# A change to a kernel

A Trainium2 kernel in raw Bass. Each change is traced through the code before it is run; then its result is given, and at the end why.

## The inputs

The reference program's inputs, by name, type and shape:

~~~text
x: float32 [3125, 128]
src: int32 [53125]
dst: int32 [53125]
edge_type_8: int32 [53125]
edge_weight: float32 [53125]
L1_gnn_W1: float32 [128, 256]
L1_gnn_asrc1: float32 [4, 64]
L1_gnn_adst1: float32 [4, 64]
L1_gnn_b1: float32 [64]
L1_gnn_g1: float32 [64]
L1_gnn_be1: float32 [64]
L1_gnn_W2: float32 [64, 256]
L1_gnn_asrc2: float32 [4, 64]
L1_gnn_adst2: float32 [4, 64]
L1_gnn_b2: float32 [64]
L1_gnn_g2: float32 [64]
L1_gnn_be2: float32 [64]
L1_gnn_Wo: float32 [64, 128]
L1_gnn_bo: float32 [128]
L2_gnn_W: float32 [8, 128, 128]
L2_gnn_W0: float32 [128, 128]
L3_gnn_Wq: float32 [128, 128]
L3_gnn_Wk: float32 [128, 128]
L3_gnn_Wv: float32 [128, 128]
L3_gnn_Wo: float32 [128, 128]
L3_gnn_bo: float32 [128]
L3_gnn_W1: float32 [128, 256]
L3_gnn_b1: float32 [256]
L3_gnn_W2: float32 [256, 128]
L3_gnn_b2: float32 [128]
L3_gnn_bn1_g: float32 [128]
L3_gnn_bn1_b: float32 [128]
L3_gnn_bn2_g: float32 [128]
L3_gnn_bn2_b: float32 [128]
~~~

## The kernel

This version passes the check below. Parts that the changes do not touch are left out, as marked.

~~~python
from contextlib import ExitStack, contextmanager
import numpy as np
import concourse.bass as bass
import concourse.mybir as mybir
P = 128
N = 3125
E = 53125
D = 128
NB = -(-N // P)
NP = NB * P
TAIL = N - (NB - 1) * P
CH = -(-E // P)
# ... lines 13 to 23 left out
HEADS, HID = 4, 64
NREL = 8
# ... lines 26 to 66 left out
        self.nc, self.ctx, self.dram = nc, ctx, dram
# ... lines 68 to 79 left out
def chained(eng, sem, start=0):
    count = [start]
    def then(ins):
        count[0] = count[0] + 1
        ins.then_inc(sem, 1)
        eng.wait_ge(sem, count[0])
    return then
# ... lines 87 to 94 left out
def order_edges(c):
# ... lines 96 to 106 left out
    with ExitStack() as ctx:
# ... lines 108 to 117 left out
        slot_at, first, remaining = (c.sb(ctx, f"ord_{n}", [CK, SLOT_PARTS]) for n in ("slot_at", "first", "remaining"))
# ... lines 119 to 129 left out
        def load(queue, tile, name, loaded, at=0):
# ... lines 131 to 134 left out
        with every_engine(nc) as block:
# ... lines 136 to 149 left out
            def _(act):
# ... lines 151 to 154 left out
                act.dma_start(w1[:, 0:F], d["L1_gnn_W1"]).then_inc(weights, 16)
                for i, n in enumerate(("L1_gnn_asrc1", "L1_gnn_adst1")):
                    act.dma_start(vectors[:, i, :], spread(d[n].rearrange("h f -> (h f)"), F)).then_inc(weights, 16)
# ... lines 158 to 201 left out
            def _(dve):
# ... lines 203 to 236 left out
                v.tensor_scalar(start[:, :], first[:, :], float(P * CH), None, ALU.min).then_inc(starts, 1)
# ... lines 238 to 246 left out
                dve.wait_ge(weights, 48)
# ... lines 248 to 281 left out
def count_bins(c):
    nc, dram = c.nc, c.dram
    with ExitStack() as ctx:
# ... lines 285 to 287 left out
        before = c.sb(ctx, "before", [P, P])
# ... lines 289 to 295 left out
        cleared, loaded, consts, step, totals, sums, blocks, blocks_turned, row_known, listed = (
            c.sem(n) for n in ("cleared", "edges_loaded", "bin_consts", "bin_step", "bin_totals", "bin_sums",
                               "blocks_known", "blocks_turned", "block_row_known", "blocks_listed"))
# ... lines 299 to 302 left out
        with every_engine(nc) as block:
# ... lines 304 to 311 left out
            def load(queue, tile, name):
                EVEN = FULL - FULL % 16
                for lo, hi in ((0, EVEN), (EVEN, FULL)):
                    queue.dma_start(tile[lo:hi, :], dram[name][lo * CH:hi * CH].rearrange("(p j) -> p j", j=CH)).then_inc(loaded, 16)
                queue.dma_start(tile[FULL:FULL + 1, 0:REST], dram[name][FULL * CH:E].rearrange("(p j) -> p j", p=1)).then_inc(loaded, 16)
# ... lines 317 to 376 left out
def place_by_counting(c):
# ... lines 378 to 382 left out
    with ExitStack() as ctx:
# ... lines 384 to 389 left out
        cleared, step, placed, empties, staged = (
            c.sem(n) for n in ("places_cleared", "place_step", "places_known", "empties_written", "rows_staged"))
        scattered = [c.sem(f"scattered{q}") for q in range(SQ)]
        with every_engine(nc) as block:
# ... lines 394 to 440 left out
            def _(act):
                act.wait_ge(placed, 1)
                def stage(i, q, at):
# ... lines 444 to 462 left out
        loaded, turned, padded, copied = (c.sem(f"{name}_{n}") for n in ("places_loaded", "places_turned", "padded", "copied"))
# ... lines 464 to 486 left out
def gather_program(c, pool, table, cols, stage, buf, staged, gathered, buffer_free, n0=0):
    def group(i, q, first):
# ... lines 489 to 492 left out
        for j in range(G):
            c.nc.gpsimd.indirect_dma_start(buf[:, q, j, 0:cols], None, table,
                                           bass.IndirectOffsetOnAxis(ap=stage[:, q, j:j + 1], axis=0)).then_inc(gathered[q], 16)
# ... lines 496 to 500 left out
def stage_indices(c, index, stage, q, n, staged):
    c.nc.scalar.copy(stage[:, q, :], index[:, ds(n * G, G)]).then_inc(staged, 1)
# ... lines 503 to 516 left out
DVE, PE = mybir.EngineType.DVE, mybir.EngineType.PE
# ... lines 518 to 540 left out
def project(c, name, source, k, products, weights_ready=None):
    nc = c.nc
    TB, RB = 2, 6 - len(products) % 2
    with ExitStack() as ctx:
# ... lines 545 to 547 left out
        turned, copied, done, out = (c.sem(f"{name}_{n}") for n in ("turned", "copied", "products", "out"))
        chunks = [(b, min(4, NB - b)) for b in range(0, NB, 4)]
        with every_engine(nc) as block:
            @block.tensor
            def _(pe):
# ... lines 553 to 559 left out
                for b in range(NB):
                    pe.wait_ge(copied, b // 4 + 1)
                    for w, f, _ in products:
                        if n >= RB:
                            pe.wait_ge(out, n - RB + 1)
                        nc.tensor.matmul(pr[n % RB][:, 0:f], xT[:, b * P:(b + 1) * P], w, start=True, stop=True).then_inc(done, 1)
# ... lines 566 to 572 left out
            def _(dve):
                n = 0
                for b in range(NB):
                    for _, f, parts in products:
                        dve.wait_ge(done, n + 1)
# ... lines 578 to 584 left out
def spread(ap, n, parts=P):
# ... lines 586 to 596 left out
EVEN_TILES = NB * CAP
SPAN = P + 128
F = HEADS * HID
SLOT_PARTS = 4
CK = SLOTS // SLOT_PARTS
# ... lines 602 to 607 left out
def count_edges(c, counts):
    nc, x, x_in = c.nc, c.x, c.dram["x"]
    row, cuts, windows = c.dst_row, nc.dram_tensor("cut_row", [EDGE0 + EVEN_TILES * P + EDGE0], bf16).ap(), c.cut_windows
    by_tile = cuts[EDGE0 - 1:EDGE0 - 1 + EVEN_TILES * P].rearrange("(b t e) -> t b e", t=CAP, e=P)
    with ExitStack() as ctx:
        src_i, dst = c.sb(ctx, "cnt_src", [P, SLOTS], i32), c.sb(ctx, "cnt_dst", [P, SLOTS])
        next16, cut16 = c.sb(ctx, "cnt_next16", [CK, SLOT_PARTS, P], f16), c.sb(ctx, "cnt_cut16", [CK, SLOT_PARTS, P], bf16)
        after, cut = c.sb(ctx, "cnt_after", [1, EDGE0 + 2 * P], f16), c.sb(ctx, "cnt_cut", [1, EDGE0 + 2 * P], bf16)
# ... lines 616 to 629 left out
        step, made, known, src_hot, dve_hot, act_hot, apart_known, used, as_int, digits, unpacked, degrees, totalled, checked = (
            c.sem(f"cnt_{n}") for n in ("step", "made", "known", "src_hot", "dve_hot", "act_hot", "apart_known", "used", "as_int",
                                        "digits", "unpacked", "degrees", "totalled", "checked"))
        turned, copied, act_copied, negated, consts, rowed, imaged, following, cut_known, cut_rowed, windowed, bordered, x_zeroed, x_loaded = (
            c.sem(f"cnt_{n}") for n in ("turned", "copied", "act_copied", "negated", "consts", "rowed", "imaged", "following", "cut_known", "cut_rowed",
                                        "windowed", "bordered", "x_zeroed", "x_loaded"))
# ... lines 636 to 649 left out
        with every_engine(nc) as block:
            @block.gpsimd
            def _(pool):
# ... lines 653 to 657 left out
                nc.gpsimd.memset(after[:, :], -3.0).then_inc(consts, 1)
# ... lines 659 to 668 left out
            def _(sp):
                sp.wait_ge(consts, 2)
                sp.dma_start(row[EDGE0:EDGE0 + SLOTS * P].rearrange("(k s e) -> s k e", k=SLOT_PARTS, e=P), c.dst16).then_inc(rowed, 16)
                sp.dma_start(row[0:EDGE0].rearrange("(p e) -> p e", p=1), after[:, 0:EDGE0]).then_inc(rowed, 16)
                sp.dma_start(row[EDGE0 + SLOTS * P:].rearrange("(p e) -> p e", p=1), after[:, :]).then_inc(rowed, 16)
# ... lines 674 to 680 left out
                sp.dma_start(next16[:, :, :], row[EDGE0 + 1:EDGE0 + 1 + SLOTS * P].rearrange("(k s e) -> s k e", k=SLOT_PARTS, e=P)).then_inc(following, 16)
# ... lines 682 to 700 left out
            def _(act):
# ... lines 702 to 706 left out
                act.wait_ge(known, 2)
# ... lines 708 to 773 left out
            def _(dve):
# ... lines 775 to 777 left out
                v.memset(pd[:, 0:NB], 0.0).then_inc(known, 1)
# ... lines 779 to 791 left out
                v.memset(total[:, :], 0.0).then_inc(known, 1)
                dve.wait_ge(known, 2)
# ... lines 794 to 832 left out
def propagate_dense(c, counts):
# ... lines 834 to 837 left out
    with ExitStack() as ctx:
# ... lines 839 to 845 left out
        step, summed, split, normed, scaled, rounded = (c.sem(f"hop_{n}") for n in ("step", "summed", "split", "normed", "scaled", "rounded"))
        first = parts[1][:, :, :].rearrange("p b f -> p (b f)").bitcast(f32)[:, 0:NB * D].rearrange("p (b f) -> p b f", f=D)
        p0, p1, p2 = (parts[0][:, :, i * D:(i + 1) * D] for i in range(PARTS))
        chunks = [(b, b + NB // 5) for b in range(0, NB, NB // 5)]
        with every_engine(nc) as block:
# ... lines 851 to 884 left out
            def _(act):
                act.wait_ge(normed, 1)
                for n, (lo, hi) in enumerate(chunks):
# ... lines 888 to 891 left out
                    nc.scalar.copy(p0[:, lo:hi, :], first[:, lo:hi, :]).then_inc(rounded, 1)
            @block.vector
            def _(dve):
# ... lines 895 to 902 left out
                for n, (lo, hi) in enumerate(chunks):
# ... lines 904 to 906 left out
                    v.tensor_tensor(p2[:, lo:hi, :], first[:, lo:hi, :], p1[:, lo:hi, :], ALU.subtract).then_inc(split, NB - 4 if hi == NB else 1)
# ... lines 908 to 949 left out
def propagate_by_edges(c):
    nc = c.nc
    table = nc.dram_tensor("hop_table", [NP, D], f32).ap()
    with ExitStack() as ctx:
# ... lines 954 to 957 left out
        stage = c.sb(ctx, "stage_hop", [P, Q, G], i32)
# ... lines 959 to 961 left out
        staged, hot, summed, added, step, scaled, tabled = (
            c.sem(f"hopedge_{n}") for n in ("staged", "hot", "summed", "added", "step", "scaled", "tabled"))
# ... lines 964 to 1060 left out
def count_and_choose(c):
# ... lines 1062 to 1067 left out
    c.dst_row = nc.dram_tensor("dst_row", [EDGE0 + EVEN_TILES * P + EDGE0], f16).ap()
    c.cut_windows = nc.dram_tensor("cut_windows", [CAP, NB, SPAN + 1], bf16).ap()
# ... lines 1070 to 1103 left out
SETS = [range(b, b + 4) for b in range(0, 20, 4)] + [range(20, 22), range(22, 25)]
# ... lines 1105 to 1141 left out
class Tiles:
    def __init__(self, c, ctx, y):
# ... lines 1144 to 1152 left out
        self.turned = sb("turned", [P, 2, CAP * P], bf16)
# ... lines 1154 to 1159 left out
        self.known = sb("known", [P, NB, 3, 2 * HEADS], bf16)
# ... lines 1161 to 1171 left out
        stage = sb("stage", [P, 3, NREL * D])
        weights = sb("weights", [P, 2 * (F + 2 * HEADS)])
        self.fresh = fresh[0:M, 0:NB * (SPAN + 1)].rearrange("p (b e) -> p b e", b=NB)
        self.kvq = fresh[:, :].bitcast(f32)[:, 0:8 * 3 * D].rearrange("p (s f) -> p s f", s=8)
        self.stage = stage
        flat = stage[:, :, :].rearrange("p s f -> p (s f)")
        self.prod = flat[:, 0:8 * D].rearrange("p (q j f) -> p q j f", q=2, j=4)
        self.score = flat[:, 8 * D:8 * D + 2 * CAP * XH].rearrange("p (q j h) -> p q j h", q=2, j=CAP)
        self.w = [weights[0:k, i * (F + 2 * HEADS):(i + 1) * (F + 2 * HEADS)] for i, k in enumerate((D, HID))]
        self.w_kvq, self.last_shift = weights[:, 0:3 * D], weights[:, 3 * D:4 * D]
        self.vectors = {n: weights[:, 4 * D + i:4 * D + i + 1] for i, n in enumerate(("bo", "bn1_g", "bn1_b", "bn2_g", "b2"))}
        self.b1 = weights[:, 4 * D + 5:4 * D + 7]
# ... lines 1184 to 1192 left out
def parts_of_scores(c, then, t, blocks):
    v = c.nc.vector
    value, rest = t.own[:, blocks[0]:blocks[-1] + 1, F:], t.rest[:, blocks[0]:blocks[-1] + 1, :]
    known = [t.known[:, blocks[0]:blocks[-1] + 1, i, :] for i in range(3)]
    own_e = t.own_e[:, blocks[0]:blocks[-1] + 1, :]
    then(v.tensor_copy(known[0], value))
    then(v.tensor_tensor(rest, value, known[0], ALU.subtract))
    then(v.tensor_copy(known[1], rest))
    v.tensor_tensor(own_e, value[:, :, 0:HEADS], value[:, :, HEADS:], ALU.add)
    then(v.tensor_tensor(known[2], rest, known[1], ALU.subtract))
    return v.scalar_tensor_tensor(own_e, own_e, SLOPE, own_e, ALU.mult, ALU.max)
class Enter:
# ... lines 1205 to 1216 stand in the diff
    def sp(self, sp):
        c, t = self.c, self.t
        sp.dma_start(t.w[0], c.w1_image).then_inc(self.first_weights, 16)
        sp.dma_start(t.src[:, :], c.src_image).then_inc(self.sourced, 16)
        sp.dma_start(t.dst[:, :], c.dst_image).then_inc(self.placed, 16)
        for lo, hi in ((0, 112), (112, P - 1)):
            sp.dma_start(t.last[lo:hi, 0:TILES], c.dst_image[lo + 1:hi + 1, 0:TILES]).then_inc(self.shifted, 16)
        sp.dma_start(t.last[P - 1:P, 0:TILES], c.dst_image[0:1, 1:TILES + 1]).then_inc(self.shifted, 16)
        for h in range(HEADS):
            sp.dma_start(t.fresh[h:HEADS * CAP:HEADS, :, :], c.cut_windows).then_inc(self.spread, 16)
        sp.dma_start(t.rel[:, :], c.rel_in_slots).then_inc(self.listed, 16)
        sp.dma_start(t.wgt[:, :], c.wgt_in_slots).then_inc(self.listed, 16)
# ... lines 1229 to 1235 stand in the diff
            if i >= 2:
                act.wait_ge(self.done, SETS[i - 2][-1] + 1)
            c.nc.scalar.copy(self.turned_x[i % 2][:, 0:m], self.turn_ps[i % 2][:, 0:m]).then_inc(self.copied, 1)
# ... lines 1239 to 1253 stand in the diff
            act.wait_ge(self.done, b + 1)
            c.nc.scalar.copy(t.own[:, b, :], self.products_ps[b % 4][:, 0:F + 2 * HEADS]).then_inc(self.out, 1)
        act.wait_ge(self.out, blocks[-1] + 1)
        store_set(act, self.table, t, blocks).then_inc(self.tabled, 16)
    def pe(self, pe):
        c, t = self.c, self.t
        def turn(i):
            if i >= 2:
                pe.wait_ge(self.copied, i - 1)
            for j, b in enumerate(SETS[i]):
                last = c.nc.tensor.transpose(self.turn_ps[i % 2][:, j * P:(j + 1) * P], c.x[:, b, :], c.ident[:, :])
            last.then_inc(self.turned, 1)
        def multiply(i):
            pe.wait_ge(self.copied, i + 1)
            for j, b in enumerate(SETS[i]):
                if b >= 4:
                    pe.wait_ge(self.out, b - 3)
                c.nc.tensor.matmul(self.products_ps[b % 4][:, 0:F + 2 * HEADS], self.turned_x[i % 2][:, j * P:(j + 1) * P], t.w[0], start=True, stop=True).then_inc(self.done, 1)
        turn(0)
        turn(1)
        pe.wait_ge(self.first_weights, 16)
        pe.wait_ge(self.step, 3)
        for i in range(len(SETS)):
            multiply(i)
            if i + 2 < len(SETS):
                turn(i + 2)
    def dve(self, dve):
        c, t, v = self.c, self.t, self.c.nc.vector
        then = chained(dve, self.step)
        then(v.memset(t.es[:, :, :, :, :], 0.0))
        then(v.memset(t.logit[:, :, :, :], 0.0))
        then(v.tensor_copy(t.iota, c.iota_row[:, :]))
        dve.wait_ge(self.placed, 16)
        dve.wait_ge(self.shifted, 16 * 3)
        last, dst = t.last[:, 0:TILES], t.dst[:, 0:TILES]
        then(v.tensor_tensor(last, dst, last, ALU.not_equal))
        final = t.last[:, CAP - 1:(NB - 1) * CAP:CAP]
        v.tensor_tensor(final, final, c.ident[:, P - 1:P].to_broadcast([P, NB - 1]), ALU.max)
        final = t.last[:, TILES - 1:TILES]
        then(v.tensor_tensor(final, final, c.ident[:, P - 1:P], ALU.max))
# ... lines 1294 to 1299 stand in the diff
        then(last)
        for i in range(2):
            last = v.tensor_reduce(t.w[1][:, F + i * HEADS:F + (i + 1) * HEADS], self.a[:, i, :].rearrange("p (h f) -> p h f", f=HID), AX, ALU.add)
        last.then_inc(self.prepared, 1)
        dve.wait_ge(self.prepared, 1)
        dve.wait_ge(self.others, 16 * 11)
        dve.wait_ge(self.turned, len(SETS))
        then(v.tensor_tensor(c.x[:, :, :], c.x[:, :, :], over_blocks(t.bo[:, :], D), ALU.add))
        then(v.reciprocal(t.rdeg[:, :], c.deg[:, :]))
# ... lines 1309 to 1311 left out
class IntoLayer:
    def __init__(self, c, t, table):
        self.c, self.t, self.table = c, t, table
        self.turned, self.copied, self.done, self.out, self.tabled, self.known, self.step = (
            c.sem(f"into2_{n}") for n in ("turned", "copied", "products", "out", "tabled", "known", "step"))
    def pe(self, pe, layer, i):
        c, t, blocks = self.c, self.t, SETS[i]
        pe.wait_ge(layer.normed, i + 1)
        if i:
            pe.wait_ge(self.copied, i)
        for j, b in enumerate(blocks):
            last = c.nc.tensor.transpose(t.pt[0:HID, j * P:(j + 1) * P], t.hidden[:, b, 0:HID], c.ident[:, :])
        last.then_inc(self.turned, 1)
        pe.wait_ge(self.copied, i + 1)
        for j, b in enumerate(blocks):
            if b >= 2:
                pe.wait_ge(self.out, b - 1)
            c.nc.tensor.matmul(t.pr[b % 2][:, 0:F + 2 * HEADS], t.turned_x[0:HID, i % 2, j * P:(j + 1) * P], t.w[1], start=True, stop=True).then_inc(self.done, 1)
    def act(self, act, layer, i):
# ... lines 1331 to 1333 left out
        if i >= 2:
            act.wait_ge(self.done, SETS[i - 2][-1] + 1)
        c.nc.scalar.activation(t.turned_x[0:HID, i % 2, 0:m], t.pt[0:HID, 0:m], ACT.Relu).then_inc(self.copied, 1)
        for b in blocks:
            act.wait_ge(self.done, b + 1)
# ... lines 1339 to 1345 left out
    def dve(self, dve, layer, i):
        dve.wait_ge(self.out, SETS[i][-1] + 1)
        then = chained(dve, self.step, 4 * i)
        parts_of_scores(self.c, then, self.t, SETS[i]).then_inc(self.known, 1)
        dve.wait_ge(self.known, i + 1)
class IntoRelations:
    def __init__(self, c, t, table):
        self.c, self.t, self.table = c, t, table
        self.early, self.late = 0, 0
        self.turned, self.copied, self.done, self.added, self.normed, self.step, self.x_turned, self.x_copied, self.x_done, self.x_out = (
            c.sem(f"into_rel_{n}") for n in ("turned", "copied", "products", "added", "normed", "step", "x_turned", "x_copied", "x_products", "x_out"))
        self.tabled = [c.sem(f"into_rel_tabled{q}") for q in range(3)]
    def pe(self, pe, layer, i):
        c, t, blocks = self.c, self.t, SETS[i]
        pe.wait_ge(layer.normed, i + 1)
        if i:
            pe.wait_ge(self.added, i)
        if self.late:
            pe.wait_ge(self.x_copied, self.late)
        for j, b in enumerate(blocks):
            last = c.nc.tensor.transpose(t.pt[0:HID, j * P:(j + 1) * P], t.hidden[:, b, 0:HID], c.ident[:, :])
        last.then_inc(self.turned, 1)
        pe.wait_ge(self.copied, i + 1)
        for j, b in enumerate(blocks):
            last = c.nc.tensor.matmul(t.pt[:, j * P:(j + 1) * P], t.turned_x[:, i % 2, j * P:(j + 1) * P], t.wo[:, :], start=True, stop=True)
        last.then_inc(self.done, 1)
        self.early += 1
# ... lines 1373 to 1394 left out
    def act(self, act, layer, i):
        c, t, m = self.c, self.t, len(SETS[i]) * P
        act.wait_ge(self.turned, i + 1)
        if i >= 2:
            act.wait_ge(self.done, i - 1)
        c.nc.scalar.activation(t.turned_x[:, i % 2, 0:m], t.pt[0:HID, 0:m], ACT.Relu).then_inc(self.copied, 1)
    def act_late(self, act, i, blocks):
# ... lines 1402 to 1409 left out
        for b in blocks:
            if b >= 3:
                act.wait_ge(self.tabled[b % 3], 16 * (b // 3))
            for n, (lo, hi) in enumerate(REL_PARTS):
                k = 3 * b + n
                act.wait_ge(self.x_done, k + 1)
                to = t.stage[:, b % 3, lo * D:hi * D] if n < 2 else t.own[:, b, 0:D]
                c.nc.scalar.copy(to, t.pr[k % 2][:, 0:(hi - lo) * D]).then_inc(self.x_out, 1)
            act.wait_ge(self.x_out, 3 * b + 3)
            act.dma_start(rows[b * P:(b + 1) * P, :, :], t.stage[:, b % 3, :].rearrange("p (r f) -> p r f", r=NREL)).then_inc(self.tabled[b % 3], 16)
    def dve(self, dve, layer, i):
        c, t, blocks, v = self.c, self.t, SETS[i], self.c.nc.vector
        lo, m = blocks[0], len(blocks)
        x = c.x[:, lo:lo + m, :]
        dve.wait_ge(self.done, i + 1)
        v.tensor_tensor(x, x, t.pt[:, 0:m * P].rearrange("p (b f) -> p b f", f=D), ALU.add).then_inc(self.added, 1)
        dve.wait_ge(self.added, i + 1)
        then = chained(dve, self.step, NORM_STEPS * i)
        norm_set(c, then, t.norm, blocks, lambda b: c.x[:, b, :]).then_inc(self.normed, 1)
        dve.wait_ge(self.normed, i + 1)
# ... lines 1430 to 1458 left out
        last = v.tensor_tensor(t.onehot[:, hot_at(ks[lo]):hot_at(ks[lo]) + m, :], t.iota.rearrange("p (o d) -> p o d", o=1).to_broadcast([P, m, P]),
                               t.dst[:, ks[lo]:ks[lo] + m].rearrange("p (j o) -> p j o", o=1).to_broadcast([P, m, P]), ALU.is_equal)
    return last
# ... lines 1462 to 1472 stand in the diff
            sp.dma_start(t.dst_wide[:, b % 2, 0:n], row[at:at + n].rearrange("(o e) -> o e", o=1).to_broadcast([P, n])).then_inc(self.wide, 16)
            sp.wait_ge(self.wide, 16 * (b + 1))
# ... lines 1475 to 1484 left out
class Layer(TurnedHots):
    def __init__(self, c, t, number, table, tabled, known, after):
        self.c, self.t, self.table, self.after = c, t, table, after
        self.number, self.tabled, self.scores_known = number, tabled, known
# ... lines 1489 to 1492 left out
            c.sem(f"{name}_{n}") for n in ("step", "hot", "kept", "laid", "raised", "lifted", "viewed", "logits",
                                           "weighed", "exped", "ready", "summed", "own_logit", "own_exped", "own_ready", "freed", "normed"))
# ... lines 1495 to 1510 left out
    def act(self, act):
# ... lines 1512 to 1535 left out
        def late(b):
            for i, blocks in LATE.get(b, []):
                self.after.act_late(act, i, blocks)
        self.turn(act, 0)
        self.turn(act, 1)
        for b in range(NB - 2):
# ... lines 1542 to 1546 left out
            if b - 1 in SET_DONE:
                self.after.act(act, self, SET_DONE[b - 1])
# ... lines 1549 to 1557 left out
        self.after.act(act, self, len(SETS) - 1)
        late(NB)
    def pe(self, pe):
# ... lines 1561 to 1576 left out
        def look_up(b):
# ... lines 1578 to 1580 left out
            for n in range(len(tiles_of(b))):
                last = c.nc.tensor.matmul(t.seen_ps[:, n * 24:(n + 1) * 24], t.turned[:, b % 2, n * P:(n + 1) * P], t.known[:, b, :, :], start=True, stop=True)
# ... lines 1583 to 1597 left out
        def late(b):
            for i, blocks in LATE.get(b, []):
                self.after.pe_late(pe, i, blocks)
        pe.wait_ge(self.scores_known[0], self.scores_known[1])
        look_up(0)
        for b in range(NB - 2):
# ... lines 1604 to 1608 left out
            if b - 1 in SET_DONE:
                self.after.pe(pe, self, SET_DONE[b - 1])
# ... lines 1611 to 1620 left out
        add_up(y, 12, len(tiles_of(y)))
        sums_may_start(z)
        add_up(z, 0, len(tiles_of(z)))
# ... lines 1624 to 1630 stand in the diff
            if b >= HOT_BLOCKS:
                dve.wait_ge(self.summed, sums_through(b - HOT_BLOCKS))
            hots(c, t, tiles_of(b)).then_inc(self.hot, 1)
# ... lines 1634 to 1695 left out
        for b in range(NB - 2):
# ... lines 1697 to 1702 left out
            if b:
                close(b - 1)
            if b - 1 in SET_DONE:
# ... lines 1706 to 1711 stand in the diff
        weigh(y)
        make_hots(z)
        messages(y)
# ... lines 1715 to 1724 left out
        self.after.dve(dve, self, len(SETS) - 1)
# ... lines 1726 to 1728 left out
class IntoCross:
    def __init__(self, c, t, table):
        self.c, self.t, self.table = c, t, table
        self.loaded, self.small, self.turned, self.copied, self.done, self.out, self.split, self.step = (
            c.sem(f"into_x_{n}") for n in ("loaded", "small", "turned", "copied", "products", "out", "split", "step"))
        self.tabled = [c.sem(f"into_x_tabled{h}") for h in range(2)]
        self.stored = [0, 0]
    def sp(self, sp, earlier):
        sp.wait_ge(earlier.done, NB)
        for i, n in enumerate("kvq"):
            sp.dma_start(self.t.w_kvq[:, i * D:(i + 1) * D], self.c.dram[f"L3_gnn_W{n}"]).then_inc(self.loaded, 16)
        d = self.c.dram
        sp.dma_start(self.t.last_shift, spread(d["L3_gnn_bn2_b"], D)).then_inc(self.small, 16)
        for n, tile in self.t.vectors.items():
            sp.dma_start(tile, d[f"L3_gnn_{n}"].rearrange("(p o) -> p o", o=1)).then_inc(self.small, 16)
        for a in range(2):
            sp.dma_start(self.t.b1[:, a:a + 1], d["L3_gnn_b1"][a * P:(a + 1) * P].rearrange("(p o) -> p o", o=1)).then_inc(self.small, 16)
    def pe(self, pe, layer, i):
        c, t, blocks = self.c, self.t, SETS[i]
        if i == 0:
            pe.wait_ge(self.loaded, 48)
        else:
            pe.wait_ge(self.copied, i)
        pe.wait_ge(layer.normed, i + 1)
        for j, b in enumerate(blocks):
            last = c.nc.tensor.transpose(t.pt[:, j * P:(j + 1) * P], c.x[:, b, :], c.ident[:, :])
        last.then_inc(self.turned, 1)
        pe.wait_ge(self.copied, i + 1)
        for j, b in enumerate(blocks):
            if b >= 2:
                pe.wait_ge(self.out, b - 1)
            c.nc.tensor.matmul(t.pr[b % 2][:, 0:3 * D], t.turned_all[:, j * P:(j + 1) * P], t.w_kvq, start=True, stop=True).then_inc(self.done, 1)
    def act(self, act, layer, i):
# ... lines 1762 to 1764 left out
        if i:
            act.wait_ge(self.done, blocks[0])
        c.nc.scalar.copy(t.turned_all[:, 0:m], t.pt[:, 0:m]).then_inc(self.copied, 1)
        for piece in pieces_of(blocks):
            half = piece[0] // 4 % 2
            for b in piece:
# ... lines 1771 to 1773 left out
                act.wait_ge(self.done, b + 1)
# ... lines 1775 to 1779 left out
    def dve(self, dve, layer, i):
        c, t, blocks, v = self.c, self.t, SETS[i], self.c.nc.vector
        pieces = [(t.kvq[:, p[0] % 8:p[0] % 8 + len(p), 2 * D:], [t.own[:, p[0]:p[-1] + 1, :].bitcast(bf16)[:, :, n * D:(n + 1) * D] for n in range(3)])
                  for p in pieces_of(blocks)]
        dve.wait_ge(self.out, blocks[-1] + 1)
        then = chained(dve, self.step, 3 * i)
        for query, parts in pieces:
            last = v.tensor_copy(parts[0], query)
        then(last)
        for query, parts in pieces:
            last = v.tensor_tensor(query, query, parts[0], ALU.subtract)
        then(last)
        for query, parts in pieces:
            last = v.tensor_copy(parts[1], query)
        then(last)
        for query, parts in pieces:
            last = v.tensor_tensor(parts[2], query, parts[1], ALU.subtract)
        last.then_inc(self.split, 1)
class Relations:
    def __init__(self, c, t, table, tabled, after):
        self.c, self.t, self.table, self.tabled, self.after = c, t, table, tabled, after
        self.step, self.hot, self.summed, self.freed, self.normed = (c.sem(f"relations_{n}") for n in ("step", "hot", "summed", "freed", "normed"))
# ... lines 1802 to 1804 left out
        for q, tabled in enumerate(self.tabled):
# ... lines 1806 to 1815 left out
    def pe(self, pe):
        c, t = self.c, self.t
        for b in range(NB):
            if b - 1 in SET_DONE:
                self.after.pe(pe, self, SET_DONE[b - 1])
            ks = tiles_of(b)
            if b >= 2:
                pe.wait_ge(self.freed, b - 1)
            pe.wait_ge(self.hot, b + 1)
            pe.wait_ge(self.gathered[b % RING_BLOCKS], arrived(b))
            for n, k in enumerate(ks):
                product = c.nc.tensor.matmul(t.pa[b % 2][:, 0:D], t.onehot[:, hot_at(k), :], t.rows[:, slot(k), 0:D], start=(n == 0), stop=(n == len(ks) - 1))
                if ends_group(n, ks):
                    product.then_inc(self.summed, 1)
        self.after.pe(pe, self, len(SETS) - 1)
    def dve(self, dve):
        c, t, v = self.c, self.t, self.c.nc.vector
        then = chained(dve, self.step)
        def make_hots(b):
            if b >= HOT_BLOCKS:
                dve.wait_ge(self.summed, sums_through(b - HOT_BLOCKS))
            for k in tiles_of(b):
                last = v.tensor_scalar(t.onehot[:, hot_at(k), :], c.iota_row[:, :], t.dst[:, k:k + 1], t.wgt[:, k:k + 1], ALU.is_equal, ALU.mult)
            last.then_inc(self.hot, 1)
        def close(b):
            dve.wait_ge(self.summed, sums_through(b))
            total = t.own[:, b, 0:D]
            v.tensor_tensor(total, total, t.pa[b % 2][:, 0:D], ALU.add).then_inc(self.freed, 1)
            dve.wait_ge(self.freed, b + 1)
            then(v.scalar_tensor_tensor(c.x[:, b, :], total, t.rdeg[:, b:b + 1], c.x[:, b, :], ALU.mult, ALU.add))
            if b in SET_DONE:
                norm_set(c, then, t.norm, SETS[SET_DONE[b]], lambda n: c.x[:, n, :]).then_inc(self.normed, 1)
                dve.wait_ge(self.normed, SET_DONE[b] + 1)
        make_hots(0)
        for b in range(NB):
            if b + 1 < NB:
                make_hots(b + 1)
            if b - 1 in SET_DONE:
                self.after.dve(dve, self, SET_DONE[b - 1])
            close(b)
        self.after.dve(dve, self, len(SETS) - 1)
class IntoSum:
    def __init__(self, c, t, small):
        self.c, self.t, self.small = c, t, small
        self.turned, self.copied, self.done, self.out, self.measured, self.shifted = (
            c.sem(f"into_sum_{n}") for n in ("turned", "copied", "products", "out", "measured", "shifted"))
# ... lines 1862 to 1864 left out
    def pe(self, pe, layer, i):
        c, t, blocks = self.c, self.t, SETS[i]
        n = self.nodes(i).stop - self.nodes(i).start
        pe.wait_ge(layer.freed, blocks[-1] + 1)
        if i:
            pe.wait_ge(self.copied, i)
        for j, b in enumerate(blocks):
            last = c.nc.tensor.transpose(t.pt[:, j * P:(j + 1) * P], t.hidden[:, b, :], c.ident[:, :])
        last.then_inc(self.turned, 1)
        if i:
            pe.wait_ge(self.out, i)
        for j, b in enumerate(blocks):
            w = width(b)
            c.nc.tensor.matmul(t.pr[0][:, j * P:j * P + w], c.x[0:w, b, :], c.ident[0:w, 0:w], start=(j == 0), stop=False)
        pe.wait_ge(self.copied, i + 1)
        c.nc.tensor.matmul(t.pr[0][:, 0:n], t.w_out[:, :], t.turned_all[:, 0:n], start=False, stop=True).then_inc(self.done, 1)
    def act(self, act, layer, i):
# ... lines 1882 to 1884 left out
        if i:
            act.wait_ge(self.done, i)
# ... lines 1887 to 1889 left out
        act.wait_ge(self.done, i + 1)
        c.nc.scalar.activation(self.y[:, self.nodes(i)], t.pr[0][:, 0:n], ACT.Identity, bias=t.vectors["bo"]).then_inc(self.out, 1)
    def dve(self, dve, layer, i):
        c, t, blocks, v = self.c, self.t, SETS[i], self.c.nc.vector
        x = c.x[:, blocks[0]:blocks[-1] + 1, :]
        dve.wait_ge(self.out, i + 1)
        v.bn_stats(t.sums[:, i * 6:(i + 1) * 6], self.y[:, self.nodes(i)]).then_inc(self.measured, 1)
        if i == 0:
            dve.wait_ge(self.small, 16 * 8)
        v.tensor_tensor(x, x, t.last_shift.rearrange("p (o f) -> p o f", o=1).to_broadcast([P, len(blocks), D]), ALU.add).then_inc(self.shifted, 1)
CHUNKS = [range(b, min(b + 4, NB)) for b in range(0, NB, 4)]
class Finish:
    def __init__(self, c, t, into, tables_made):
        self.c, self.t, self.into, self.tables_made = c, t, into, tables_made
        (self.loaded, self.step, self.biased, self.bias_known, self.scaled, self.first, self.relu, self.second, self.added, self.measured,
         self.centred, self.summed, self.stats, self.placed, self.normed, self.ended, self.stored) = (
            c.sem(f"finish_{n}") for n in ("loaded", "step", "biased", "bias_known", "scaled", "first", "relu", "second", "added", "measured",
# ... lines 1907 to 1929 left out
    def sp(self, sp):
        c, out = self.c, self.c.dram["out"]
        for semaphore, count in self.tables_made:
            sp.wait_ge(semaphore, count)
        sp.dma_start(self.w1, c.dram["L3_gnn_W1"]).then_inc(self.loaded, 16)
        sp.dma_start(self.w2, c.dram["L3_gnn_W2"].rearrange("(a p) f -> p a f", p=P)).then_inc(self.loaded, 16)
        for g, blocks in list(enumerate(CHUNKS))[:3] + [(5, CHUNKS[5]), (6, CHUNKS[6])] + list(enumerate(CHUNKS))[3:5]:
            if blocks[-1] < 20:
                sp.wait_ge(self.normed, blocks[-1] + 1)
            else:
                sp.wait_ge(self.ended, blocks[-1] - 19)
            lo, m = blocks[0] * P, len(blocks)
            if width(blocks[-1]) == P:
                sp.dma_start(out[lo:lo + m * P, :].rearrange("(b p) f -> p b f", p=P), c.x[:, blocks[0]:blocks[-1] + 1, :]).then_inc(self.stored, 16)
            else:
                sp.dma_start(out[lo:N, :], c.x[0:TAIL, blocks[0], :]).then_inc(self.stored, 16)
        sp.wait_ge(self.stored, 16 * len(CHUNKS))
    def pe(self, pe):
# ... lines 1948 to 1954 left out
        def first(g):
            n = self.nodes(g)
            pe.wait_ge(self.scaled, g + 1)
            for a in range(2):
# ... lines 1959 to 1961 left out
                c.nc.tensor.matmul(self.hidden_ps[k % 4][:, 0:n.stop - n.start], self.w1[:, a * P:(a + 1) * P], self.y1[:, n], start=True, stop=True).then_inc(self.first, 1)
# ... lines 1963 to 1989 left out
    def act(self, act):
        c = self.c
        act.wait_ge(self.bias_known, 1)
        for g in range(len(CHUNKS)):
            n = self.nodes(g)
            for a in range(2):
                k = 2 * g + a
                act.wait_ge(self.first, k + 1)
# ... lines 1998 to 2005 left out
        then = chained(dve, self.step)
# ... lines 2007 to 2060 left out
AFTER_CROSS = {}
for _i, _blocks in enumerate(SETS[:-1]):
    AFTER_CROSS.setdefault(min(_blocks[-1] + 2, NB - 1), []).append(_i)
class Cross(TurnedHots):
    def __init__(self, c, t, table, tabled, split, after):
        self.c, self.t, self.table, self.tabled, self.split, self.after = c, t, table, tabled, split, after
        super().__init__(c, "cross")
        self.step, self.hot, self.viewed, self.reduced, self.clipped, self.exped, self.ready, self.summed, self.freed = (
            c.sem(f"cross_{n}") for n in ("step", "hot", "viewed", "reduced", "clipped", "exped", "ready", "summed", "freed"))
# ... lines 2070 to 2077 left out
        for half, tabled in enumerate(self.tabled):
# ... lines 2079 to 2085 left out
    def act(self, act):
# ... lines 2087 to 2089 left out
        for b in range(NB):
# ... lines 2091 to 2099 left out
            if b - 1 in SET_DONE:
                self.after.act(act, self, SET_DONE[b - 1])
        self.after.act(act, self, len(SETS) - 1)
    def pe(self, pe):
        c, t = self.c, self.t
        def look_up(b, lo, hi):
            pe.wait_ge(self.turned_made, b + 1)
            query = t.query(b)
            for j in range(lo, min(hi, len(quads_of(b)))):
                for m, n in enumerate(quads_of(b)[j]):
                    for i in range(3):
                        last = c.nc.tensor.matmul(self.looked_ps[j][:, m * P:(m + 1) * P], t.turned[:, b % 2, n * P:(n + 1) * P], query[:, i, :], start=(i == 0), stop=(i == 2))
            last.then_inc(self.looked, 1)
# ... lines 2113 to 2126 stand in the diff
            pe.wait_ge(self.hot, b + 1)
            for j, tiles in enumerate(quads_of(b)):
                pe.wait_ge(self.ready, QUADS[b] + j + 1)
                for n in tiles:
                    k = ks[n]
                    product = c.nc.tensor.matmul(t.pa[b % 2][:, 0:D + XH], t.onehot[:, hot_at(k), :], t.rows[:, slot(k), D:2 * D + XH], start=(n == 0), stop=(n == len(ks) - 1))
                    if ends_group(n, ks):
                        product.then_inc(self.summed, 1)
        self.after.pe(pe, self, len(SETS) - 1)
    def dve(self, dve):
        c, t, v = self.c, self.t, self.c.nc.vector
        then = chained(dve, self.step)
# ... lines 2139 to 2185 left out
        for b in range(NB):
# ... lines 2187 to 2192 left out
            if b - 3 in SET_DONE:
                self.after.dve(dve, self, SET_DONE[b - 3])
        close(NB - 1)
        self.after.dve(dve, self, len(SETS) - 1)
def layers_by_blocks(c, y):
    nc = c.nc
    tables = [nc.dram_tensor(f"gat_table{i + 1}", [NP, FW], f32).ap() for i in range(2)]
    rel_table = nc.dram_tensor("rel_table_b", [NREL * NP, D], f32).ap()
    kv_table = nc.dram_tensor("kv_table_b", [NP, 2 * D], f32).ap()
    with ExitStack() as ctx:
        t = Tiles(c, ctx, y)
        enter = Enter(c, t, tables[0])
        between, leave = IntoLayer(c, t, tables[1]), IntoRelations(c, t, rel_table)
        first = Layer(c, t, 0, tables[0], enter.tabled, (enter.known, 1), between)
        second = Layer(c, t, 1, tables[1], between.tabled, (between.known, len(SETS)), leave)
# ... lines 2208 to 2210 left out
        relations = Relations(c, t, rel_table, leave.tabled, into_cross)
        cross = Cross(c, t, kv_table, into_cross.tabled, into_cross.split, into_sum)
        with every_engine(nc) as block:
# ... lines 2214 to 2220 stand in the diff
                last.sp(sp)
            @block.gpsimd
            def _(pool):
                enter.pool(pool)
                pool.wait_ge(enter.sourced, 16)
                first.pool(pool)
                second.pool(pool)
                pool.wait_ge(enter.listed, 32)
# ... lines 2229 to 2231 left out
            def _(act):
                enter.act(act)
                act.wait_ge(enter.numbered, 1)
                first.act(act)
# ... lines 2236 to 2240 left out
            def _(pe):
                enter.pe(pe)
                first.pe(pe)
# ... lines 2244 to 2247 left out
            @block.vector
            def _(dve):
# ... lines 2250 to 2256 stand in the diff
                last.dve(dve)
def store(c, y):
    nc, out = c.nc, c.dram["out"]
# ... lines 2260 to 2266 left out
def sum_pass(c, name, table, index, acc):
    nc = c.nc
    with ExitStack() as ctx:
        onehot = c.sb(ctx, f"{name}_onehot", [P, Q, G, P])
        rows = c.sb(ctx, f"{name}_rows", [P, Q, G, D])
        stage = c.sb(ctx, f"{name}_stage", [P, Q, G], i32)
# ... lines 2273 to 2275 left out
        with every_engine(nc) as block:
            @block.gpsimd
            def _(pool):
                gather_program(c, pool, table, D, stage, rows, staged, gathered,
                               lambda g: pool.wait_ge(summed, g - Q + 1))
            @block.scalar
            def _(act):
                stage_program(c, act, index, stage, staged, gathered)
# ... lines 2284 to 2309 left out
def stage_program(c, act, index, stage, staged, gathered):
    for q in range(Q):
        stage_indices(c, index, stage, q, q, staged)
    with act.Fori(0, ITERS - 1) as i:
        for q in range(Q):
            act.wait_ge(gathered[q], (i + 1) * G * 16)
            stage_indices(c, index, stage, q, i * Q + q + Q, staged)
def attend(c, name, source, k, w_in, asrc_in, adst_in, bias_in, g_in, b_in, hidden):
    nc = c.nc
    F = HEADS * HID
# ... lines 2320 to 2322 left out
    with ExitStack() as ctx:
# ... lines 2324 to 2329 left out
        with ExitStack() as wctx:
# ... lines 2331 to 2333 left out
            with every_engine(nc) as block:
                @block.sync
                def _(sp):
                    pairs = [(w[:, 0:F], w_in)]
                    pairs += [(a[:, i, :], spread(v.rearrange("h f -> (h f)"), F, k)) for i, v in enumerate((asrc_in, adst_in))]
# ... lines 2339 to 2376 left out
def attention_maxima(c, name, h_table, s_table, acc, es_node, top, ed_max, es_edge):
    nc = c.nc
    with ExitStack() as ctx:
        onehot = c.sb(ctx, f"{name}_onehot_a", [P, Q, G, P])
        rows = c.sb(ctx, f"{name}_rows_a", [P, Q, G, HEADS])
        stage = c.sb(ctx, f"{name}_stage_a", [P, Q, G], i32)
# ... lines 2383 to 2388 left out
        tabled, staged, hot, turned, masked, shown, reduced, merged, step, kept, minus_set = (
            c.sem(f"{name}_a_{n}") for n in ("tabled", "staged", "hot", "turned", "masked", "shown", "reduced", "merged", "step", "kept", "minus"))
# ... lines 2391 to 2469 left out
def attention_sums(c, name, h_table, acc, es_node, ed_max, es_edge):
    nc = c.nc
    F = HEADS * HID
    W = F + HEADS
    with ExitStack() as ctx:
# ... lines 2475 to 2479 left out
        stage = c.sb(ctx, f"{name}_stage_b", [P, Q, G], i32)
# ... lines 2481 to 2484 left out
        staged, hot, turned, copied, seen, lg, exped, ready, summed, added, step, own_logit, own_exp = (
            c.sem(f"{name}_b_{n}") for n in ("staged", "hot", "turned", "copied", "seen", "logits", "exped", "ready",
                                             "summed", "added", "step", "own_logit", "own_exp"))
# ... lines 2488 to 2624 left out
    loaded, step = c.sem(f"{name}_loaded"), c.sem(f"{name}_bias_added")
# ... lines 2626 to 2641 left out
        step = c.sem(f"{name}_step")
# ... lines 2643 to 2646 left out
def relate(c):
    nc, d = c.nc, c.dram
    table = nc.dram_tensor("rel_table", [NREL * NP, D], f32).ap()
    with ExitStack() as ctx:
        acc = c.sb(ctx, "rel_acc", [P, NB, D])
        with ExitStack() as wctx:
# ... lines 2653 to 2655 left out
            R = 4
            products = [(w[:, r:r + R, :], R * D, [(0, R * D, (lambda r: lambda b: out[:, b, r:r + R, :].rearrange("p r f -> p (r f)"))(r), None)])
# ... lines 2658 to 2669 left out
        step = c.sem("rel_step")
# ... lines 2671 to 2729 left out
    step = c.sem(f"{name}_last_step")
# ... lines 2731 to 2735 left out
def edge_attention(c, table, query, acc):
    nc = c.nc
    W = D + XH
    with ExitStack() as ctx:
# ... lines 2740 to 2745 left out
        stage = c.sb(ctx, "xa_stage", [P, Q, G], i32)
# ... lines 2747 to 2749 left out
        staged, hot, turned, copied, seen, scored, exped, ready, summed, added, step = (
            c.sem(f"xa_{n}") for n in ("staged", "hot", "turned", "copied", "seen", "scored", "exped", "ready", "summed", "added", "step"))
# ... lines 2752 to 2859 left out
        step, masked, asked, summed = (c.sem(f"{name}_{n}") for n in ("step", "masked", "asked", "summed"))
# ... lines 2861 to 2891 left out
def mlp(c, name, y, w1, b1, w2, out):
    nc = c.nc
    A = DFF // P
    with ExitStack() as ctx:
# ... lines 2896 to 2900 left out
        turned, copied, first, relu, second, summed = (c.sem(f"{name}_mlp_{n}") for n in ("turned", "copied", "first", "relu", "second", "summed"))
        chunks = [(b, min(4, NB - b)) for b in range(0, NB, 4)]
        with every_engine(nc) as block:
            @block.tensor
            def _(pe):
# ... lines 2906 to 2911 left out
                for n, (b0, m) in enumerate(chunks):
                    pe.wait_ge(copied, n + 1)
                    for a in range(A):
# ... lines 2915 to 2917 left out
                        nc.tensor.matmul(ph[k % 3][:, 0:m * P], w1[:, a * P:(a + 1) * P], yT[:, b0 * P:(b0 + m) * P], start=True, stop=True).then_inc(first, 1)
# ... lines 2919 to 2926 left out
            def _(act):
# ... lines 2928 to 2930 left out
                for n, (b0, m) in enumerate(chunks):
                    for a in range(A):
                        k = n * A + a
                        act.wait_ge(first, k + 1)
# ... lines 2935 to 2950 left out
def kernel(**inputs):
# ... lines 2952 to 2954 left out
    arrays, dram = {}, {}
    for name in INPUTS:
        a = np.ascontiguousarray(inputs[name])
        arrays[f"in_{name}"] = a
        dram[name] = nc.dram_tensor(f"in_{name}", a.shape, mybir.dt.from_np(a.dtype), kind="ExternalInput").ap()
    dram["out"] = nc.dram_tensor("out_0", (N, D), f32, kind="ExternalOutput").ap()
    build(nc, dram)
    return run(nc, [arrays], core_ids=[0]).results[0]["out_0"]
~~~

## The check

Each version is built for the chip and then run in the instruction-level simulator with its race detector on. The run must end, and the outputs must be finite and agree with the reference within bounds. A version can fail by a data race, a semaphore race, a deadlock, NaN or inf, wrong values, a read of memory that it has not written, or a refusal by the build. The simulator fills memory that was never written with NaN and refuses most reads of bytes that still belong to an earlier tile.

## Change 1, to the kernel above

~~~diff
--- before.py
+++ after.py
@@ -1205,12 +1205,12 @@
     def __init__(self, c, t, table):
         self.c, self.t, self.table = c, t, table
         spare = t.onehot[:, :, :].rearrange("p k d -> p (k d)")
-        self.a = spare[0:HID, 0:2 * F].rearrange("p (i f) -> p i f", i=2)
+        self.a = t.stage[0:HID, 0, 0:2 * F].rearrange("p (i f) -> p i f", i=2)
         self.row = c.dst_row
         (self.first_weights, self.weights, self.others, self.prepared, self.sourced, self.placed, self.shifted, self.listed,
-         self.step, self.spread, self.numbered, self.turned, self.copied, self.done, self.out, self.tabled, self.known) = (
+         self.step, self.late_step, self.spread, self.numbered, self.turned, self.copied, self.done, self.out, self.tabled, self.known) = (
             c.sem(f"enter_{n}") for n in ("first_weights", "weights", "others", "prepared", "sourced", "placed", "shifted", "listed",
-                                          "step", "spread", "numbered", "turned", "copied", "products", "out", "tabled", "known"))
+                                          "step", "late_step", "spread", "numbered", "turned", "copied", "products", "out", "tabled", "known"))
         self.turn_ps = [t.pt, t.es_ps]
         self.turned_x = [t.turned_all[:, :], t.apart[:, :].bitcast(f32)[:, 0:4 * P]]
         self.products_ps = [t.pr[0], t.pr[1], t.top_ps, t.seen_ps]
@@ -1229,7 +1229,7 @@
     def pool(self, pool):
         self.c.nc.gpsimd.iota(self.t.node[:, :], [[0, 1]], base=0, channel_multiplier=1, allow_small_or_imprecise_dtypes=True).then_inc(self.numbered, 1)
     def act(self, act):
-        c, t, d = self.c, self.t, self.c.dram
+        c, t = self.c, self.t
         for i, blocks in enumerate(SETS):
             m = len(blocks) * P
             act.wait_ge(self.turned, i + 1)
@@ -1239,15 +1239,17 @@
             if i:
                 self.evacuate(act, i - 1)
         self.evacuate(act, len(SETS) - 1)
+    def sp_late(self, sp):
+        c, t, d = self.c, self.t, self.c.dram
         pairs = [(t.w[1][:, 0:F], d["L1_gnn_W2"])]
         pairs += [(self.a[:, j, :], spread(d[f"L1_gnn_{m}2"].rearrange("h f -> (h f)"), F, HID)) for j, m in enumerate(("asrc", "adst"))]
         for tile, ap in pairs:
-            act.dma_start(tile, ap).then_inc(self.weights, 16)
+            sp.dma_start(tile, ap).then_inc(self.weights, 16)
         pairs = [(t.params[:, i, j, :], spread(d[f"L1_gnn_{m}{n}"], HID)) for i, n in enumerate("12") for j, m in enumerate(("b", "g", "be"))]
         pairs += [(t.wo[:, :], d["L1_gnn_Wo"]), (t.bo[:, :], spread(d["L1_gnn_bo"], D))]
         pairs += [(t.w_rel[:, 0:NREL, :], d["L2_gnn_W"].rearrange("r d o -> d r o")), (t.w_rel[:, NREL, :], d["L2_gnn_W0"]), (t.w_out[:, :], d["L3_gnn_Wo"])]
         for tile, ap in pairs:
-            act.dma_start(tile, ap).then_inc(self.others, 16)
+            sp.dma_start(tile, ap).then_inc(self.others, 16)
     def evacuate(self, act, i):
         c, t, blocks = self.c, self.t, SETS[i]
         for b in blocks:
@@ -1294,6 +1296,9 @@
         dve.wait_ge(self.out, NB)
         parts_of_scores(c, then, t, range(NB)).then_inc(self.known, 1)
         dve.wait_ge(self.known, 1)
+    def dve_late(self, dve):
+        c, t, v = self.c, self.t, self.c.nc.vector
+        then = chained(dve, self.late_step)
         dve.wait_ge(self.weights, 48)
         for i in range(2):
             last = v.tensor_tensor(self.a[:, i, :], self.a[:, i, :], t.w[1][:, 0:F], ALU.mult)
@@ -1462,11 +1467,15 @@
 class TurnedHots:
     def __init__(self, c, name):
         self.wide, self.apart_made, self.turned_made, self.looked = (c.sem(f"{name}_{n}") for n in ("wide", "apart", "turned", "looked"))
-    def sp(self, sp, row, earlier=None):
+    def sp(self, sp, row, earlier=None, enter=None):
         t = self.t
         if earlier is not None:
             sp.wait_ge(earlier.turned_made, NB)
+        if enter is not None:
+            sp.wait_ge(enter.tabled, 16 * len(SETS))
         for b in range(NB):
+            if b == 2 and enter is not None:
+                enter.sp_late(sp)
             if b >= 2:
                 sp.wait_ge(self.turned_made, b - 1)
             at, n = EDGE0 + b * CAP * P, len(tiles_of(b)) * P
@@ -1624,7 +1633,7 @@
         late(z)
         self.after.pe(pe, self, len(SETS) - 1)
         late(NB)
-    def dve(self, dve):
+    def dve(self, dve, enter=None):
         c, t, v = self.c, self.t, self.c.nc.vector
         then = chained(dve, self.step)
         def make_hots(b):
@@ -1706,6 +1715,8 @@
                 norm(SET_DONE[b - 1])
                 self.after.dve(dve, self, SET_DONE[b - 1])
             view(b + 1)
+            if b == 1 and enter is not None:
+                enter.dve_late(dve)
         x, y, z = NB - 3, NB - 2, NB - 1
         at_nodes(x)
         raise_(y)
@@ -2113,14 +2124,14 @@
         pe.wait_ge(self.split, len(SETS))
         look_up(0, 0, AHEAD)
         for b in range(NB):
+            for i in AFTER_CROSS.get(b, []):
+                self.after.pe(pe, self, i)
             for j in range(AHEAD, len(quads_of(b))):
                 pe.wait_ge(self.viewed, QUADS[b] + j - AHEAD + 1)
                 look_up(b, j, j + 1)
             if b + 1 < NB:
                 pe.wait_ge(self.viewed, QUADS[b + 1])
                 look_up(b + 1, 0, AHEAD)
-            for i in AFTER_CROSS.get(b, []):
-                self.after.pe(pe, self, i)
             ks = tiles_of(b)
             if b >= 2:
                 pe.wait_ge(self.freed, b - 1)
@@ -2214,7 +2225,7 @@
             @block.sync
             def _(sp):
                 enter.sp(sp)
-                first.sp(sp, enter.row)
+                first.sp(sp, enter.row, enter=enter)
                 into_cross.sp(sp, between)
                 second.sp(sp, enter.row, first)
                 cross.sp(sp, enter.row, second)
@@ -2250,7 +2261,7 @@
                 enter.dve(dve)
                 dve.wait_ge(enter.spread, 16 * HEADS)
                 dve.wait_ge(enter.numbered, 1)
-                first.dve(dve)
+                first.dve(dve, enter)
                 second.dve(dve)
                 relations.dve(dve)
                 cross.dve(dve)
~~~

### Trace

1. The hunks in diff order.
 - `Enter.__init__`: `self.a` moves from the `onehot` spare to `t.stage[0:HID, 0, 0:2 * F]`, and a semaphore `late_step` is added.
 - `Enter.act`: loses 3 `weights` DMAs and 11 `others` DMAs, which become `sp_late` on the SP queue.
 - `Enter.dve`: the part from `dve.wait_ge(self.weights, 48)` onward becomes `dve_late`, with its own chain.
 - `TurnedHots.sp`: waits `enter.tabled` at 16*7 and calls `sp_late` at b == 2.
 - `Layer.dve`: calls `dve_late` after `view(2)` at b == 1.
 - `Cross.pe`: the `AFTER_CROSS` call moves ahead of the look-ups.
 - Call sites: they pass `enter` for the first layer only.

2. Counts. The first `pairs` list has W2, asrc and adst, so 3*16 = 48, matching the wait. The second has 6 params, `wo`, `bo`, two `w_rel` and `w_out`: 11, matching `16 * 11`. `late_step` is new, and `chained` starts it at 0, so its waits 1, 2, ... follow only its own increments. `enter.step` keeps its earlier values and PE's wait for 3.

3. Shape of the new `a`. `stage` is [128, 3, 1024]; F = 256, so 2F = 512 fits in row 0. It covers partitions 0-63, and `t.w[1]` also starts at partition 0. The DVE multiply therefore has both SBUF inputs in quadrant 0. The spread DMAs fill both i rows before `weights` reaches 48, so nothing unwritten is read.

4. Does the first layer use `stage` while `a` is live? The views `prod` and `score` lie over it: `prod` at 0:1024, `score` above. Their uses are not printed. `IntoRelations.act_late` writes `t.stage[:, b % 3, ...]` and stores it while the second layer's engines run the same `Layer` code. A `Layer` scratch in `stage` would already collide there. The first layer's `after` is `IntoLayer`, which does not name `stage` in its printed lines. By the time `act_late` of the second layer writes, DVE has waited `prepared`, and the second layer's later signals follow that wait. The region is free.

5. `t.w[1]` is weights columns 264:528, partitions 0-63, disjoint from `t.w[0]` at 0:264. PE first reads it in `between.pe`, behind `layer.normed >= 1`. `SET_DONE` keys are last blocks (`SETS[SET_DONE[b]]` in `Relations`), so the first `norm` comes in DVE iteration b = 4. `dve_late` at b = 1 has by then waited `prepared`. The order load, multiply, reduce, normed, matmul stands. The later overwrite by `w_kvq` sits behind `sp.wait_ge(earlier.done, NB)`.

6. Which reads used to rely on DVE having waited `others` before the first layer began? `params` feeds the norm, first at b = 4. `wo`, `w_rel` and `w_out` belong to the second layer or later. `bo` is read in `dve_late` itself. The open point is `close(0)`, which runs at b = 1 before `dve_late`; its body is left out. Were the bias added there, `params` would be read before DVE has waited `others`. Parameters b, g and be stand together in one tile and the norm is called per set, but the body is not printed, so this remains a residue.

7. Could the late loads overwrite something the first layer is using? Earlier they finished before `first.dve` started. Apart from `a` (step 4) and `bo`, which `Enter.dve` had already read, anything the first layer wrote there would have destroyed the parameters, and anything `Enter` left there for it would have been lost. The other destinations are private through that layer.

8. `c.x + bo` now runs in the middle of the first layer. It waits `enter.turned >= 7`, the last PE transpose of `c.x`. `IntoLayer` transposes `t.hidden`, not `c.x`. The next printed use is `IntoRelations.dve`, on the same engine after the chain's wait. `rdeg` is read in `Relations`.

9. Deadlock through SP? SP waits `enter.tabled` 112. That needs `enter.act`, which needs PE and `step` 3 from DVE; none needs `first.sp`. ACT issues all seven stores before `first.act`. SP then sends wide rows 0 and 1 with no `turned_made` wait, and at b = 2 issues the 14 loads before `wait_ge(turned_made, 1)`. `view(2)` on DVE needs block 2 turned, which needs wide row 2. SP sends it after merely issuing the loads and after block 0's turn, which does not need `dve_late`. DVE then waits only for DMA and for the old `turned`. No cycle appears.

10. Does a `tabled` wait with several DMAs on one semaphore mislead? 112 is the full total of seven stores, so only complete landing meets it.

11. `Cross.pe`. `AFTER_CROSS` keys are 5, 9, 13, 17, 21, 23. At b = 5, `IntoSum.pe` waits `freed >= 4`, so `close(3)`. Formerly this came after look_up(5, rest) and look_up(6, first); now it comes before. PE has finished the sums of block 4, so block 3's sums exist. The danger would be DVE needing block 5's later quads before `close(3)`. The loop ends with `close(NB - 1)` outside, so iteration 4 holds `close(3)`. PE cannot look up block 5's rest until the sums of block 4 are issued, so DVE must finish block 4's messages before viewing that rest. `close(3)` belongs to the same iteration, though its exact line is unseen.

12. The ACT side: `after.act(0)` comes in iteration 4, waiting `turned` from PE iteration 5. `copied` then releases PE. ACT has only three lines before its loop, which leaves little room for a prologue running exps a block ahead; the exps of block 4 need look-ups PE has issued by the end of iteration 4. At i = 1, b = 9, PE waits `freed >= 8`, `copied >= 1`, `out >= 1`: the same pattern. The last, b = 23, waits `freed >= 22`, with block 22's sums issued. Set 6 remains after the loop.

13. PSUM under the move: `IntoSum` writes `t.pt` and `t.pr[0]`. Outstanding look-ups at the call are the first AHEAD quads of one block, both before and after the move. DVE's shift of `c.x` still follows `out`, and PE's matmul still reads `c.x` before `done`.

14. Weighing. No printed line shows a failure. The riskiest new access is `a` in `stage`, closed by the second layer sharing code with `act_late`. Remaining doubts are the unseen `close` bodies: a hang in `Cross` if `close(b-1)` sits behind views of b+1, or an early parameter read. The forecast is a pass.

Verdict before the run: it passes the check (chance of passing: 79 in 100).

### Result

The version passed the check. It also gave the right result on a Trainium2 chip.

## Why change 1 passed

A near version failed with a data race:

~~~text
RaceCondition: Single-core race (core 0)
WRITE(t_onehot) without proper synchronization with prior op WRITE(t_onehot) which is DVE instruction #2438, but this WRITE is only synchronized with DVE instructions through #2428. The current op is SDMA packets on HWDGE queue of SP (qSPDynamicHW) engines 0,1,2,3,4,5,6,7,8,9,10,11,12,13,14,15 (#42 on engine 0).
Prior Instruction I-22957 : DVE TensorTensor wait:S[enter_numbered]>=1 out=[dt.float32@t_onehot_set:[[4608, 128], [1, 768]]] in=[dt.float32@t_small_ps1_set+384:[[512, 128], [0, 6], [1, 128]], dt.float32@t_dst_set:[[448, 128], [1, 6], [0, 128]]] op=AluOpType.is_equal 
[cut]
~~~

From that version to this one:

~~~diff
--- before.py
+++ after.py
@@ -1206,5 +1206,5 @@
         self.c, self.t, self.table = c, t, table
         spare = t.onehot[:, :, :].rearrange("p k d -> p (k d)")
-        self.a = spare[0:HID, 0:2 * F].rearrange("p (i f) -> p i f", i=2)
+        self.a = t.stage[0:HID, 0, 0:2 * F].rearrange("p (i f) -> p i f", i=2)
         self.row = c.dst_row
         (self.first_weights, self.weights, self.others, self.prepared, self.sourced, self.placed, self.shifted, self.listed,
~~~

The rule comes from the code and the message: a DMA may write a buffer that another engine has used only once a wait or a barrier covers that engine's accesses. The easiest place to break was the scratch `self.a`. In the kernel before the change it lay over the first 512 columns of `t.onehot`. That was safe because `Enter.dve` waited `weights` at 48 and then `prepared`, so the loads and reads of `a` were over before `first.dve` made its hots.

The change issues the loads from SP at `b == 2`, while the first layer is running. SP has by then waited only for `enter.tabled` and its own `wide` and, in this layer, not yet for `turned_made`. In the near version, `a` stayed in `onehot`. The message names an SP-queue write to `t_onehot` against DVE #2438, a TensorTensor writing columns 0 to 767, ordered only through #2428. That DVE instruction is the first hots, behind `enter_numbered`; the DMA is likely the asrc or adst load.

`self.a = t.stage[0:HID, 0, 0:2 * F]...` removes the overlap. The printed writer of `t.stage` is `act_late`, which `IntoRelations` runs in the second layer, after `dve_late` has waited `prepared`. The loads reach the multiply through `dve.wait_ge(self.weights, 48)`, and `t.w[1]` reaches PE behind `layer.normed`.

The trace in hindsight. The forecast was right. Step 4 decided it: it asked who else uses `stage` while `a` is live, though it did not spell out that leaving `a` in `onehot` would race with the first hots. Its answer partly leans on left-out users of `prod` and `score` and on an inference from the second layer. Recounted: 3 loads give 48, 11 others give 176, `tabled` reaches 112, and the `AFTER_CROSS` keys are 5, 9, 13, 17, 21, 23. Steps 6, 11 and 12 rested on unprinted `close` and ACT bodies. The result settles both doubts of step 14: no hang in `Cross`, and no parameter read before its load.

To carry over. When a load into borrowed scratch is moved from before a phase into the middle of it, list who reads or writes the lending buffer in that phase, and check that the issuing queue has waited for them or that the scratch has moved elsewhere.
